# A change to a kernel

A Trainium2 kernel in Tile. Each change is traced through the code before it is run; then its result is given, and at the end why.

## The inputs

From the reference program:

~~~python
kernel_name = 'mk_perceiver_d1_seqx_r2_0d6eca'
~~~

The reference program's inputs, by name, type and shape:

~~~text
x: float32 [1, 256, 512]
ctx_1024: float32 [1, 25088, 512]
L0_xattn_Wq: float32 [512, 512]
L0_xattn_bq: float32 [512]
L0_xattn_Wk: float32 [512, 512]
L0_xattn_bk: float32 [512]
L0_xattn_Wv: float32 [512, 512]
L0_xattn_bv: float32 [512]
L0_attn_w_in: float32 [1536, 512]
L0_attn_kernel_offsets: float32 [16, 16]
L0_attn_kernel_amplitudes: float32 [16, 16]
L0_attn_kernel_sharpness: float32 [16, 16]
L0_ffn_Wg: float32 [512, 8]
L0_ffn_W1: float32 [8, 512, 1024]
L0_ffn_W2: float32 [8, 512, 1024]
L0_ffn_W3: float32 [8, 1024, 512]
~~~

## The kernel

This version passes the check below. Parts that the changes do not touch are left out, as marked.

~~~python
from contextlib import ExitStack
import concourse.bass as bass
import concourse.tile as tile
from concourse import mybir
from concourse._compat import with_exitstack
F32 = mybir.dt.float32
F32R = mybir.dt.float32r
AF = mybir.ActivationFunctionType
ALU = mybir.AluOpType
AX = mybir.AxisListType
PSUM = bass.MemoryType.PSUM
DRAM = bass.MemoryType.DRAM
D = 512
NTOK = 256
NQ = 128
NH = 8
NK = 12544
CB = 512
E = 8
HID = 1024
CAPS = (192, 128, 128, 128, 64, 64, 64, 64)
NT = E + 1
ORDER = (0, 4, 1, 5, 2, 6, 3, 7)
NM = 256
SAFE = 2.0**60
NBLK = 29
LEAD = 11
AHEAD = 8
FIRST = 4
AH = 16
HD = 32
XSCALE = 0.125
ASCALE = 1.0 / (HD ** 0.5)
EPS = 1e-5
def bias_ap(rep, h, p, p2, by_query, more):
    o, base = {0: (1, 127), 1: (0, 128), -1: (0, 127)}[p - p2]
    row = rep[2 * h + o, 0, :]
    part, free = ([1, 128], [255, 128]) if by_query else ([255, 128], [1, 128])
    return bass.AP(tensor=row.tensor, offset=row.offset + base, ap=[part, *more, free])
def rank_top(nc, pool, lg, tri, mask):
    shape = [128, lg.shape[1], E, E]
    mine = lg.unsqueeze(3).broadcast_to(shape)
    other = lg.unsqueeze(2).broadcast_to(shape)
    gt = pool.tile(shape, F32, name="ggt", bufs=2)
    nc.vector.tensor_tensor(gt, other, mine, ALU.is_gt)
    eq = pool.tile(shape, F32, name="geq", bufs=2)
    nc.vector.tensor_tensor(eq, other, mine, ALU.is_equal)
    nc.vector.tensor_mul(eq, eq, tri.unsqueeze(1).broadcast_to(shape))
    nc.vector.tensor_add(gt, gt, eq)
    rank = pool.tile(shape[:3], F32, name="grank", bufs=2)
    nc.vector.reduce_sum(rank, gt, axis=AX.X)
    nc.vector.tensor_scalar(mask, rank, 1.5, None, ALU.is_lt)
def combine(nc, pool, lg, mask, comb):
    nm = pool.tile([128, 1], F32, name="gnm", bufs=2)
    nc.vector.tensor_reduce(nm, lg, AX.X, ALU.max, negate=True)
    em = pool.tile([128, E], F32, name="gem", bufs=2)
    nc.scalar.activation(em, lg, AF.Exp, bias=nm)
    nc.vector.tensor_mul(em, em, mask)
    sm = pool.tile([128, 1], F32, name="gsm2", bufs=2)
    nc.vector.reduce_sum(sm, em, axis=AX.X)
    nc.vector.reciprocal(sm, sm)
    nc.vector.tensor_scalar(comb, em, sm, None, ALU.mult)
@with_exitstack
def perceiver_kernel(
    ctx: ExitStack,
    tc: tile.TileContext,
    x, ctxT, wqT, wkT, wvT, bq, bk, bv,
    winT, toff, tamp, tsh, wg, w1, w2, w3,
    ident_d, ii_d, sel_d, rel_d, tri_d, lt_d, iota_d, caps_d,
    out,
):
    nc = tc.nc
    out_v = out.rearrange("(i p) c -> i p c", p=2)
    const = ctx.enter_context(tc.tile_pool(name="const", bufs=1))
    fast = ExitStack()
    small = fast.enter_context(tc.tile_pool(name="small", bufs=4))
    dram = ctx.enter_context(tc.tile_pool(name="dram", bufs=2, space=DRAM))
    psp = fast.enter_context(tc.tile_pool(name="psp", bufs=4, space=PSUM))
    aux = {"pool": None, "tag": "av"}
    rawp = fast.enter_context(tc.tile_pool(name="raw", bufs=8))
    attn = ExitStack()
    blk = attn.enter_context(tc.tile_pool(name="blk", bufs=NBLK, side="right"))
    def ps_tile(tag, shape=(128, 512)):
        if tag == "pt":
            tag = aux["tag"]
        pool = aux["pool"]
        if tag in ("pj", "av"):
            pool, tag = psp, "pj"
        return pool.tile(list(shape), F32, tag=tag, name=f"ps_{tag}")
    def raw_tile(dt=F32, shape=(128, 512)):
        return rawp.tile(list(shape), dt, tag="raw", name="raw")
    def blk_tile(shape=(128, 2, 512), dt=F32R):
        return blk.tile(list(shape), dt, tag="blk", name="blk")
    def r32(ap):
        return ap.bitcast(F32)
    def split(hi, lo, src, eng_hi=None, eng_lo=None):
        (eng_hi or nc.scalar.copy)(hi, src)
        (eng_lo or nc.vector).tensor_sub(lo, src, r32(hi))
    def split_pair(src, eng_hi=None, eng_lo=None):
        t = blk_tile()
        split(t[:, 0, :], t[:, 1, :], src, eng_hi, eng_lo)
        return t[:, 0, :], t[:, 1, :]
    def mm3(ps, lhs, rhs, nk):
        for k in range(nk):
            mm3_step(ps, lhs(k), rhs(k), k == 0, k == nk - 1)
    def mm3_step(ps, lhs, rhs, start, stop):
        (lh, ll), (rh, rl) = lhs, rhs
        for i, (a, b) in enumerate(((lh, rh), (lh, rl), (ll, rh))):
            nc.tensor.matmul(ps, a, b, start=start and i == 0, stop=stop and i == 2)
    tri = const.tile([128, E, E], F32, name="tri")
    lt = const.tile([128, 128], F32R, name="lt")
    ones_r = const.tile([128, 128], F32R, name="ones_r")
    iota = const.tile([128, CAPS[0]], F32, name="iota")
    caps = const.tile([128, E], F32, name="caps")
    wg_sb = const.tile([128, 4, E], F32, name="wg_sb")
    ones = const.tile([128, 128], F32, name="ones")
    nc.vector.memset(ones, 1.0)
    bad = const.tile([128, 3], F32, name="bad")
    flag = const.tile([128, 2 + E], mybir.dt.int32, name="flag")
    left = const.tile([128, 2, E], F32, name="left")
    mhalf = const.tile([128, 1], F32, name="mhalf")
    nc.vector.memset(mhalf, -0.5)
    def ln_stats(st, src, c):
        nc.vector.bn_stats(st[:, c, :], src[:, c * 128 : c * 128 + 128])
    def layernorm(dst, src, st=None, eng=None):
        if st is None:
            st = small.tile([128, 4, nc.vector.BN_STATS_DIM], F32, name="ln_st")
            for c in range(4):
                ln_stats(st, src, c)
        mv = small.tile([128, nc.vector.BN_AGGR_DIM], F32, name="ln_mv")
        nc.vector.bn_aggr(mv, st)
        ve = small.tile([128, 1], F32, name="ln_ve")
        nc.vector.tensor_scalar(ve, mv[:, 1:2], EPS, None, ALU.add)
        rs = small.tile([128, 1], F32, name="ln_rs")
        nc.gpsimd.tensor_tensor(rs, ve, mhalf, ALU.pow)
        (eng or nc.vector).tensor_scalar(dst, src, mv[:, 0:1], rs, ALU.subtract, ALU.mult)
    def turn4(src, tag="pt"):
        pt = ps_tile(tag, (128, 4, 128))
        for c in range(4):
            nc.tensor.transpose(pt[:, c, :], src[:, c * 128 : (c + 1) * 128], ident)
        return pt
    blocks = [(p, t0, min(CB, NK - t0)) for p in range(2) for t0 in range(0, NK, CB)]
    NB = len(blocks)
    xraw = {}
    cx = {}
    def load_chunk(b, c):
        p, t0, n = blocks[b]
        r = raw_tile()
        nc.sync.dma_start(out=r[:, :n], in_=ctxT[p, c * 128 : (c + 1) * 128, t0 : t0 + n])
        xraw[b, c] = r
    def csplit(b, c, *engs):
        n = blocks[b][2]
        r = xraw.pop((b, c))
        t = blk_tile()
        h, l = t[:, 0, :n], t[:, 1, :n]
        split(h, l, r[:, :n], *engs)
        cx[b, c] = (h, l)
    wraw = {}
    def load_w(nm, src, c):
        wraw[nm, c] = raw_tile()
        nc.sync.dma_start(out=wraw[nm, c], in_=src[c * 128 : (c + 1) * 128, :])
    warm = const.tile([128, 1], F32, name="warm")
# ... lines 163 to 166 left out
    bk_sb = const.tile([128, 4], F32, name="bk_sb")
    nc.sync.dma_start(out=bk_sb, in_=bk)
    x1 = const.tile([128, 2, D], F32, name="x1")
    nc.sync.dma_start(out=x1, in_=x.rearrange("(i p) c -> i p c", p=2))
    ident = const.tile([128, 128], F32, name="ident")
    nc.sync.dma_start(out=ident, in_=ident_d)
    bq_sb = const.tile([128, 4], F32, name="bq_sb")
    nc.sync.dma_start(out=bq_sb, in_=bq)
    ii = const.tile([128, 64], F32, name="ii")
    nc.sync.dma_start(out=ii, in_=ii_d)
    with ExitStack() as xs:
        aux["pool"] = xs.enter_context(tc.tile_pool(name="pss", bufs=1, space=PSUM))
        wp = xs.enter_context(tc.tile_pool(name="xw", bufs=1))
        pp = xs.enter_context(tc.tile_pool(name="pp", bufs=2))
        qd = wp.tile([128, 2, NH, 2, NQ], F32R, name="qd")
# ... lines 182 to 186 left out
        def row_half(g):
            return slice(64 * g, 64 * g + 64)
        def unit_k(b, j):
            n = blocks[b][2]
            s = slice(j * 128, j * 128 + 128)
            ps = ps_tile("pj")
            mm3(ps[:, :n], lambda k: (wk[k][0][:, s], wk[k][1][:, s]), lambda k: cx[b, k], 4)
            return lambda: k_done(ps, b, j)
        def k_done(ps, b, j):
            n = blocks[b][2]
            t = blk_tile()
            for g in range(2):
                r, o = row_half(g), row_half(1 - g)
                bias = bk_sb[r, j : j + 1]
                nc.scalar.activation(t[r, g, :n], ps[r, :n], AF.Identity, bias=bias)
                nc.vector.scalar_tensor_tensor(
                    t[o, g, :n], ps[r, :n], bias, r32(t[r, g, :n]), ALU.add, ALU.subtract
                )
            kt[b, j] = t
        def v_step(ps, b, i, k):
            s = slice(i * 128, i * 128 + 128)
            mm3_step(ps, (cx[b, k][0][:, s], cx[b, k][1][:, s]), wv[k], k == 0, k == 3)
        def v_done(ps, b, i):
            t = blk_tile((128, NH, 2, 64))
            psv = ps.rearrange("t (h d) -> t h d", h=NH)
            split(t[:, :, 0, :], t[:, :, 1, :], psv)
            vt[b, i] = t
        def unit_v(b, i):
            ps = ps_tile("pj")
            for k in range(4):
                v_step(ps, b, i, k)
            return lambda: v_done(ps, b, i)
        def units(b):
            nch = blocks[b][2] // 128
            return [lambda j=j: unit_k(b, j) for j in range(4)] + [
                lambda i=i: unit_v(b, i) for i in range(nch)
            ]
        vps = [ps_tile("pj") for i in range(4)]
# ... lines 225 to 227 left out
        def start_turn():
            for p in range(2):
                layernorm(xn[:, p, :], x1[:, p, :])
            for c in range(4):
                wq[c] = split_pair(wraw["q", c], nc.scalar.copy, nc.gpsimd)
                load_w("k", wkT, c)
            for p in range(2):
                s = slice(p * 128, p * 128 + 128)
                split(xh[:, :, s], xl[:, :, s], turn4(xn[:, p, :], "s"))
# ... lines 237 to 246 left out
        for j in range(4):
            wk[j] = split_pair(wraw["k", j], nc.scalar.copy, nc.gpsimd)
            load_chunk(1, j)
            s = slice(j * 128, j * 128 + 128)
            ps = ps_tile("pj", (128, NTOK))
            mm3(
                ps,
                lambda k: (wq[k][0][:, s], wq[k][1][:, s]),
                lambda k: (xh[:, k, :], xl[:, k, :]),
                4,
            )
            for g in range(2):
# ... lines 259 to 266 left out
                nc.vector.tensor_copy(q[o, :, 0, :], r32(q[r, :, 0, :]))
                nc.scalar.copy(q[o, :, 1, :], r32(q[r, :, 1, :]))
        bv_sb = raw_tile()
        nc.sync.dma_start(out=bv_sb, in_=bv.partition_broadcast(128))
        nc.gpsimd.tensor_add(x1, x1, bv_sb.unsqueeze(1).broadcast_to([128, 2, D]))
        bias_dram = dram.tile([AH, 2, 256], F32, name="bias_dram", bufs=1)
        xf_dram = dram.tile([128, 4, NTOK], F32, name="xf_dram", bufs=1)
        bias_rep = dram.tile([AH * 2, 128, 256], F32, name="bias_rep", bufs=1)
        def tisa():
            rel = raw_tile()
            nc.sync.dma_start(out=rel, in_=rel_d.partition_broadcast(128))
            sel = small.tile([128, 2, AH], F32, name="sel", bufs=1)
            nc.sync.dma_start(out=sel, in_=sel_d)
            prm = small.tile([128, 3, 2], F32, name="prm", bufs=1)
            for i, t in enumerate((toff, tamp, tsh)):
                nc.sync.dma_start(
                    out=prm[:, i, :], in_=t.rearrange("(t h) k -> (h k) t", t=2)
                )
            return rel, sel, prm
        def tisa_t(st, t):
            rel, sel, prm = st
            nsh = small.tile([128, 1], F32, name="nsh")
# ... lines 289 to 296 left out
            am = small.tile([128, AH], F32, name="am")
            nc.vector.tensor_scalar(am, sel[:, t, :], prm[:, 1, t : t + 1], None, ALU.mult)
            return am, diff
        def tisa_end(parts):
            psb = ps_tile("av", (AH, 512))
            for t in range(2):
                nc.tensor.matmul(psb, *parts[t], start=(t == 0), stop=(t == 1))
            bsb = raw_tile()[:AH, :]
            bm = small.tile([AH, 1], F32, name="bm", bufs=1)
            nc.vector.reduce_max(bm, psb, axis=AX.X)
            nc.vector.tensor_scalar(bsb, psb, bm, None, ALU.subtract)
            nc.gpsimd.dma_start(out=bias_dram.rearrange("h o m -> h (o m)"), in_=bsb)
        def tisa_rep(h):
            r = raw_tile().rearrange("p (o m) -> p o m", o=2)
            nc.sync.dma_start(out=r, in_=bias_dram[h].partition_broadcast(128))
            nc.sync.dma_start(
                out=bias_rep[2 * h : 2 * h + 2].rearrange("o p m -> p o m"), in_=r
            )
# ... lines 315 to 317 left out
        def first(b):
            return blocks[b][1] == 0
        mxs = {}
        def key_max(b, j):
            p = blocks[b][0]
            if j == 0:
                mxs[p] = small.tile([128, NH], F32, name="mx", bufs=2)
# ... lines 325 to 335 left out
        def set_shift(p, mx):
            pt = ps_tile("av", (NH, NQ))
            nc.tensor.transpose(pt, mx, ident)
            m8 = small.tile([NH, NQ], F32, name="m8", bufs=1)
            m1 = small.tile([NH, 1], F32, name="m1", bufs=1)
            nc.vector.reduce_max(m1, pt, axis=AX.X)
            nc.vector.tensor_scalar(m8, ones[:NH, :], m1, -XSCALE, ALU.mult, ALU.mult)
            ps = ps_tile("av", (128, NH))
            nc.tensor.matmul(ps, m8, ident[:NH, :NH], start=True, stop=True)
            shift[p] = wp.tile([128, NH], F32, name=f"shift{p}")
            nc.vector.tensor_copy(shift[p], ps)
        def scores(b, j):
            nch = blocks[b][2] // 128
            return exps(b, j, score(b, j, ps_tile("s", (128, 4, 2, 2, NQ))[:, :nch])())
        def score(b, j, ps):
# ... lines 351 to 361 left out
            def done():
                e = pp.tile([128, 4, 2, NQ], F32, name="e")
                lo = pp.tile([128, 4, 2, NQ], F32, name="slo", bufs=1)
                nc.scalar.copy(lo[:, :nch], ps[:, :, :, 1, :])
                nc.vector.tensor_add(e[:, :nch], lo[:, :nch], ps[:, :, :, 0, :])
                return e
            return done
        def exps(b, j, e):
            p, t0, n = blocks[b]
            for g in range(2):
                ev = e[:, : n // 128, g, :]
                nc.scalar.activation(
                    ev, ev, AF.Exp, bias=shift[p][:, 2 * j + g : 2 * j + g + 1], scale=XSCALE
                )
            return e
        def halves(b, j, e):
            p, t0, n = blocks[b]
            nch = n // 128
            t = pp.tile([128, 4, 2, 2, NQ], F32R, name="ptt")
            split(t[:, :nch, :, 0, :], t[:, :nch, :, 1, :], e[:, :nch])
            e = e.rearrange("t i h q -> t i (h q)")
            if first(b) and j == 0:
                lacc[p] = wp.tile([128, NH, NQ], F32, name="lacc")
            l = lacc[p][:, 2 * j : 2 * j + 2, :].rearrange("t h q -> t (h q)")
            u = e[:, 0:2, :]
            if nch == 4:
                u = pp.tile([128, 2, 2 * NQ], F32, name="lsum", bufs=1)
# ... lines 389 to 411 left out
        def add_up(b, j, ps):
            p = blocks[b][0]
            if first(b):
                if j == 0:
                    acc[p] = wp.tile([128, 4, 2, 2 * NQ], F32, name="acc")
                nc.scalar.copy(acc[p][:, j], ps)
            else:
                nc.vector.tensor_add(acc[p][:, j], acc[p][:, j], ps)
        lsum = {}
        stats = {}
        def before(p, j, eng):
            a = acc[p][:, j, :, :NQ]
            eng.tensor_add(a, a, acc[p][:, j, :, NQ:])
        def key_sums(p, j):
            if j == 0:
                lsum[p] = small.tile([128, NH], F32, name="lsm", bufs=2)
            ps = ps_tile("av", (128, 2))
            for g in range(2):
                nc.tensor.matmul(
                    ps[:, g : g + 1], lacc[p][:, 2 * j + g, :], ones[:, 0:1],
                    start=True, stop=True,
                )
            nc.vector.tensor_copy(lsum[p][:, 2 * j : 2 * j + 2], ps)
        def finish(p, j):
            if j == 0:
                stats[p] = small.tile([128, 4, nc.vector.BN_STATS_DIM], F32, name="st", bufs=2)
            ps = ps_tile("av", (128, 128))
            for g in range(2):
                nc.tensor.matmul(
                    ps[:, 64 * g : 64 * g + 64], acc[p][:, j, g, :NQ], ii,
                    start=True, stop=True,
                )
            rl = small.tile([128, 2], F32, name="rl")
            nc.vector.reciprocal(rl, lsum[p][:, 2 * j : 2 * j + 2])
            t = small.tile([128, 2, 64], F32, name="afin0", bufs=2)
            nc.vector.tensor_mul(
                t, ps.rearrange("q (h d) -> q h d", h=2),
                rl.unsqueeze(2).broadcast_to([128, 2, 64]),
            )
            xs_ = x1[:, p, 128 * j : 128 * j + 128]
            nc.vector.tensor_add(xs_, xs_, t.rearrange("q h d -> q (h d)"))
            ln_stats(stats[p], x1[:, p, :], j)
        def in_range(p):
            ok = small.tile([128, NH], F32, name="ok")
            nc.vector.tensor_scalar(ok, lsum[p], SAFE, None, ALU.is_le)
            nc.vector.scalar_tensor_tensor(
                ok, lsum[p], 1.0 / SAFE, ok, ALU.is_ge, ALU.mult
            )
            nc.vector.reduce_sum(bad[:, p : p + 1], ok, axis=AX.X)
        wi = {}
        wi_raw = {}
        sa = {}
        def load_wi(i):
            g, c = divmod(i, 4)
            wi_raw[i] = raw_tile()
            e0 = (0, 2 * D, D)[g]
            nc.sync.dma_start(
                out=wi_raw[i], in_=winT[c * 128 : (c + 1) * 128, e0 : e0 + D]
            )
        def split_wi(i):
            wi[i] = split_pair(
                wi_raw.pop(i), nc.scalar.copy, nc.gpsimd
            )
        def load_bias(i):
            bt = blk_tile((128, 2, 2, 2, 128), F32)
            for p2 in range(2):
                for p in range(2):
                    src = bias_ap(bias_rep, 2 * i, p, p2, False, [[2 * 128 * 256, 2]])
                    nc.sync.dma_start(out=bt[:, :, p2, p, :], in_=src)
            sa["bt", i] = bt
        def sa_norm(p):
            if p == 0:
                sa["xn"] = blk_tile(dt=F32)
            layernorm(sa["xn"][:, p, :], x1[:, p, :], stats[p])
        def sa_turn(p):
            if p == 0:
                sa["xh"] = blk_tile((128, 4, NTOK))
                sa["xl"] = blk_tile((128, 4, NTOK))
            s = slice(p * 128, p * 128 + 128)
            split(sa["xh"][:, :, s], sa["xl"][:, :, s], turn4(sa["xn"][:, p, :]))
        def sa_v(p):
            s = slice(p * 128, p * 128 + 128)
            ps = ps_tile("pj")
            mm3(ps, lambda k: (sa["xh"][:, k, s], sa["xl"][:, k, s]), lambda k: wi[8 + k], 4)
            nc.scalar.copy(sa["v", p][:, :, :HD], ps.rearrange("t (h d) -> t h d", h=AH))
        def sa_ones():
            for p in range(2):
                sa["v", p] = blk_tile((128, AH, 2 * HD), F32)
                nc.gpsimd.memset(sa["v", p][:, :, HD:], 1.0)
        def sa_kq(j, g):
            s = slice(j * 128, j * 128 + 128)
            ps = ps_tile("pj", (128, NTOK))
            mm3(
                ps,
                lambda k: (wi[4 * g + k][0][:, s], wi[4 * g + k][1][:, s]),
                lambda k: (sa["xh"][:, k, :], sa["xl"][:, k, :]),
                4,
            )
            t = blk_tile((128, 4, NTOK))
            f = ASCALE if g else 1.0
            def rows(i):
                return slice(32 * i, 32 * i + 32)
            for i in range(4):
                o = [c for c in range(4) if c != i]
                lo, hi = (o[1], o[0]) if g else (o[0], o[1])
                nc.scalar.mul(t[rows(i), i, :], ps[rows(i), :], f)
                if j > 0 and g == 0:
                    nc.gpsimd.tensor_copy(t[rows(hi), i, :], r32(t[rows(i), i, :]))
                else:
                    nc.scalar.mul(t[rows(hi), i, :], ps[rows(i), :], f)
                nc.vector.scalar_tensor_tensor(
                    t[rows(lo), i, :], ps[rows(i), :], f, r32(t[rows(i), i, :]),
                    ALU.mult, ALU.subtract,
                )
                if i == 3:
                    nc.vector.tensor_copy(t[rows(o[2]), i, :], r32(t[rows(lo), i, :]))
            sa[g, j] = t
        extra = {}
        def at(b, h, f, *a):
            extra.setdefault((b, h), []).append((f, a))
        def tail_consts():
            nc.sync.dma_start(out=tri, in_=tri_d.partition_broadcast(128))
            r = raw_tile()
            nc.sync.dma_start(out=r[:, :128], in_=lt_d)
            nc.vector.tensor_copy(lt, r[:, :128])
            nc.vector.tensor_copy(ones_r, ones)
            nc.sync.dma_start(out=iota, in_=iota_d.partition_broadcast(128))
            nc.sync.dma_start(out=caps, in_=caps_d.partition_broadcast(128))
            nc.sync.dma_start(out=wg_sb, in_=wg.rearrange("(c p) e -> p c e", p=128))
        at(1, 0, tail_consts)
        st = {}
        at(0, 2, lambda: st.update(r=tisa()))
        at(1, 1, lambda: st.update(a=tisa_t(st["r"], 0)))
        at(1, 2, lambda: st.update(b=tisa_t(st["r"], 1)))
        at(1, 3, lambda: tisa_end((st["a"], st["b"])))
        for h in range(AH):
            at(3 + h, 3, tisa_rep, h)
        half = NB // 2
        for j in range(4):
            at(half - 1, (2, 2, 3, 3)[j], key_max, half, j)
        for j in range(4):
            at(half, 0, lambda j=j: (before(0, j, nc.vector), key_sums(0, j), finish(0, j)))
        at(half, 1, in_range, 0)
        at(NB - 2, 0, sa_norm, 0)
        at(NB - 2, 1, sa_turn, 0)
        for i in range(8):
            at(NB - 4 + i // 4, i % 4, load_wi, i)
            at(NB - 3 + i // 4, i % 4, split_wi, i)
            if i < 4:
                at(NB - 2, i, load_wi, 8 + i)
        at(NB - 2, 3, sa_ones)
        for j in range(4):
            unit_k(0, j)()
            csplit(1, j, nc.scalar.copy, nc.gpsimd)
            if j > 1:
                key_max(0, j - 2)
        for c in range(4):
            load_chunk(2, c)
        ahead = units(1)
        for i in range(3):
            f = ahead.pop(0)()
            if i < 2:
                key_max(0, 2 + i)
            f()
        pend = None
        evac = []
        for b in range(NB - 1):
            todo = ahead if b == 0 else units(b + 1)
            for j in range(4):
                e = scores(b, j)
                for f in evac:
                    f()
                evac = []
                if b + 2 < NB:
                    for c in ((0,), (1, 2), (3,), ())[j]:
                        csplit(b + 2, c, nc.scalar.copy, nc.gpsimd)
                if b + 3 < NB:
                    load_chunk(b + 3, j)
# ... lines 590 to 592 left out
                t = halves(b, j, e)
                add = attend(*pend) if pend is not None else None
                for f in u:
                    f()
                if add is not None:
                    add_up(*pend[:2], add)
                for f, a in extra.get((b, j), ()):
                    f(*a)
                evac = [f() for f in now[1:]]
                pend = (b, j, t)
            for c in range(4):
                cx.pop((b, c), None)
        b = NB - 1
        n = blocks[b][2] // 128
        es_, ts = {}, {}
        ps = {}
        def scores_last(j):
            if j % 2 == 0:
                ps[0] = ps_tile("s", (128, 4, 2, 2, NQ))
            return score(b, j, ps[0][:, 2 * (j % 2) : 2 * (j % 2) + n])
        engines = {mybir.EngineType.Activation, mybir.EngineType.DVE}
        with tc.manual_schedule(engines=engines):
            for j in range(2):
                es_[j] = scores_last(j)
            for f in evac:
                f()
            for j in range(2):
                es_[j] = es_[j]()
            for j in range(6):
                if j < 4:
                    e = exps(b, j, es_.pop(j))
                    ts[j] = halves(b, j, e)
                    before(1, j, nc.gpsimd)
                if j == 0:
                    add_up(*pend[:2], attend(*pend))
                    for i in range(2, 4):
                        es_[i] = scores_last(i)
                if j < 2:
                    es_[j + 2] = es_[j + 2]()
                if 0 < j < 5:
                    pa = attend(b, j - 1, ts.pop(j - 1))
                    a = acc[1][:, j - 1, :, :NQ]
                    for i in range(2):
                        nc.vector.tensor_add(a, a, pa[:, :, i * NQ : i * NQ + NQ])
                    key_sums(1, j - 1)
                if 2 <= j:
                    split_wi(6 + j)
                if j > 1:
                    finish(1, j - 2)
            sa_norm(1)
            sa_turn(1)
        for i in range(8):
            load_bias(i)
        for g in range(2):
            sa_kq(0, g)
        sa_v(0)
        in_range(1)
    with ExitStack() as es:
        aux["pool"] = es.enter_context(tc.tile_pool(name="pst", bufs=2, space=PSUM))
        aux["tag"] = "turn"
        mp = es.enter_context(tc.tile_pool(name="moe", bufs=1))
        seq = []
        for i in range(E + 1):
            if i < E:
                seq += [
                    (ORDER[i], n, c, g) for g in range(2) for n in (1, 2) for c in range(2)
                ]
            if i > 0:
                seq += [(ORDER[i - 1], 3, c, 0) for c in range(4)]
        wts = {}
        wrawq = []
        ids = {}
        mw = {}
        state = {"loaded": 0, "split": 0}
        def wload(n):
            for r, m, c, g in seq[state["loaded"] : state["loaded"] + n]:
                if r not in ids:
                    ids[r] = nc.values_load(
                        flag[0:1, 2 + r : 3 + r], engines=[mybir.EngineType.SP],
                        min_val=0, max_val=E - 1,
                    )
                src = {1: w1, 2: w2, 3: w3}[m]
                src = src[bass.ds(ids[r], 1), c * 256 : c * 256 + 256, g * 512 : g * 512 + 512]
                t = mw["raw"].tile([128, 2, 512], F32, name="wraw")
                src = src.rearrange("e (k p) d -> p (e k) d", p=128)
                nc.sync.dma_start(out=t, in_=src)
                wrawq.append(t)
            state["loaded"] += n
        def wsplit(n):
            for r, m, c, g in seq[state["split"] : state["split"] + n]:
                src = wrawq.pop(0)
                t = mw["split"].tile([128, 2, 2, 512], F32R, name="wsplit")
                hi, lo = t[:, 0], t[:, 1]
                i = state["split"]
                (nc.scalar.copy if i % 4 else nc.vector.tensor_copy)(hi, src)
                for k, eng in enumerate((nc.vector if i % 6 == 5 else nc.gpsimd, nc.vector)):
                    eng.tensor_sub(lo[:, k, :], src[:, k, :], r32(hi[:, k, :]))
                    wts[r, m, 2 * c + k, g] = hi[:, k, :], lo[:, k, :]
                state["split"] += 1
                wload(1)
        xf = mp.tile([128, 4, NTOK], F32, name="xf")
        lg = mp.tile([128, 2, E], F32, name="glg")
        mask = mp.tile([128, 2, E], F32R, name="mask")
        slot = mp.tile([128, 2, E], F32, name="slot")
        comb = mp.tile([128, 2, E], F32, name="comb")
        combr = mp.tile([128, 2, E], F32, name="combr")
        perm = mp.tile([128, E, E], F32, name="perm")
        slotr = mp.tile([128, 2, E], F32, name="slotr")
        sel = mp.tile([128, 2, NT, 128], F32R, name="gsel")
        selT = mp.tile([128, NT, 2, 128], F32R, name="selT")
        rls = mp.tile([128, 4, 2, 4], F32, name="rls")
        xs = {}
        def route_norm():
# ... lines 706 to 708 left out
            mv = small.tile([128, 2, nc.vector.BN_AGGR_DIM], F32, name="rt_mv", bufs=1)
            for p in range(2):
                nc.vector.bn_aggr(mv[:, p], sa["st"][:, p])
            ve = small.tile([128, 2], F32, name="rt_ve", bufs=1)
            nc.vector.tensor_scalar(ve, mv[:, :, 1], EPS, None, ALU.add)
            rs = small.tile([128, 2], F32, name="rt_rs", bufs=1)
# ... lines 715 to 720 left out
        def route_turn(p):
            pt = turn4(xs["n", p])
            nc.scalar.copy(xf[:, :, p * 128 : p * 128 + 128], pt)
        def route_split(p):
            split(xs["h", p], xs["l", p], xs["n", p], None, nc.gpsimd)
        def route_rank(p):
# ... lines 727 to 732 left out
            lgT = small.tile([E, 128], F32, name="lgT", bufs=2)
            nc.scalar.copy(lgT, ps)
            ps = ps_tile("pt", (128, E))
            nc.tensor.transpose(ps, lgT, ident[:E, :E])
            nc.vector.tensor_copy(lg[:, p, :], ps)
            rank_top(nc, small, lg[:, p : p + 1, :], tri, mask[:, p : p + 1, :])
        def by_rank(dst, src):
            shape = [128, 2, E, E]
            t = small.tile(shape, F32, name="byr", bufs=1)
            nc.vector.tensor_mul(
                t, perm.unsqueeze(1).broadcast_to(shape), src.unsqueeze(2).broadcast_to(shape)
            )
            nc.vector.reduce_sum(dst, t, axis=AX.X)
        def route_order():
# ... lines 747 to 749 left out
            key = small.tile([128, E], F32, name="key", bufs=1)
# ... lines 751 to 760 left out
            ge = small.tile(shape, F32, name="kge", bufs=1)
# ... lines 762 to 765 left out
            pos = small.tile([128, E], F32, name="pos", bufs=1)
# ... lines 767 to 778 left out
        def stacked(q):
            return q >= 4
        def rank(q):
            return q if q < E else 0
        def route_sel(q):
            for p in range(2):
                slots, out_ = iota[:, :128], sel[:, p, q, :]
                if stacked(q):
                    o = 128 if q == E else 0
                    slots = iota[:, o : o + 64].unsqueeze(1).broadcast_to([128, 2, 64])
                    out_ = out_.rearrange("t (a s) -> t a s", a=2)
                nc.vector.tensor_scalar(
                    out_, slots, slotr[:, p, rank(q) : rank(q) + 1], None, ALU.is_equal
                )
        def route_comb(p):
            combine(nc, small, lg[:, p, :], r32(mask[:, p, :]), comb[:, p, :])
        def route_left():
            cape = small.tile([128, E], F32, name="cape", bufs=1)
            t = small.tile([128, E, E], F32, name="kge", bufs=1)
# ... lines 798 to 802 left out
            over = small.tile([128, 2, E], F32, name="over", bufs=1)
# ... lines 804 to 807 left out
            big = small.tile([128, 2], F32, name="gbig", bufs=1)
            nc.vector.tensor_reduce(big[:, 0:1], over, AX.XY, ALU.add)
            ok = small.tile([128, 2 * AH], F32, name="aok", bufs=1)
            sums = rls.rearrange("t g p h -> t (g p h)")
            nc.vector.tensor_scalar(ok, sums, SAFE, None, ALU.is_le)
            nc.vector.scalar_tensor_tensor(ok, sums, 1.0 / SAFE, ok, ALU.is_ge, ALU.mult)
            nc.vector.reduce_sum(bad[:, 2:3], ok, axis=AX.X)
            nc.vector.reduce_sum(big[:, 1:2], bad, axis=AX.X)
            nc.vector.tensor_scalar(
                big[:, 1:2], big[:, 1:2], -1.0, 2.0 * (NH + AH), ALU.mult, ALU.add
            )
            nc.vector.tensor_add(big[:, 0:1], big[:, 0:1], big[:, 1:2])
            tot = ps_tile("pt", (128, 2))
            nc.tensor.matmul(tot, ones, big, start=True, stop=True)
            nc.vector.tensor_copy(flag[:, 0:2], tot)
            nc.sync.dma_start(out=xf_dram, in_=xf)
        with tc.tile_pool(name="sal", bufs=6) as lp:
            po = {}
            def logits(h):
                j, i = divmod(h, 4)
                r = slice(0, 128 if i == 3 else 96)
                ps = ps_tile("s", (128, 2, NTOK))
                for c in range(2):
                    nc.tensor.matmul(
                        ps[:, c, :], sa[0, j][r, i, c * 128 : c * 128 + 128], sa[1, j][r, i, :],
                        start=True, stop=True,
                    )
                e = lp.tile([128, 2, NTOK], F32, name="lg")
                bt = sa["bt", h // 2][:, h % 2].rearrange("m c a q -> m c (a q)")
                nc.vector.tensor_add(e, ps, bt)
                nc.scalar.activation(e, e, AF.Exp)
                return e
            def values(h, e, p):
                if h % 4 == 0 and p == 0:
                    po[h // 4] = ps_tile("av" if h else "turn", (128, 2, 4, 2 * HD))
                for c in range(2):
                    nc.tensor.matmul(
                        po[h // 4][:, p, h % 4, :], e[:, c, p * 128 : p * 128 + 128],
                        sa["v", c][:, h, :], start=(c == 0), stop=(c == 1),
                    )
            def sa_done(g):
                ps = po.pop(g)
                rl = rls[:, g]
                nc.vector.reciprocal(rl, ps[:, :, :, HD])
                t = lp.tile([128, 2, 4, HD], F32, name="afin", bufs=2)
                nc.vector.tensor_mul(
                    t, ps[:, :, :, :HD], rl.unsqueeze(3).broadcast_to([128, 2, 4, HD])
                )
                xs_ = x1[:, :, 128 * g : 128 * g + 128]
                nc.vector.tensor_add(xs_, xs_, t.rearrange("q p h d -> q p (h d)"))
                for p in range(2):
                    ln_stats(sa["st"][:, p], x1[:, p, :], g)
            sa["st"] = small.tile([128, 2, 4, nc.vector.BN_STATS_DIM], F32, name="st2", bufs=1)
            es_ = {}
            for h in range(AH):
                es_[h] = logits(h)
                if h == 0:
                    sa_v(1)
                if h % 4 == 0 and h < 12:
                    for g in range(2):
                        sa_kq(h // 4 + 1, g)
                if h > 1:
                    for p in range(2):
                        values(h - 2, es_[h - 2], p)
                if h % 4 == 3 and h > 3:
                    sa_done(h // 4 - 1)
            with tc.high_priority(300):
                for h in (14, 15):
                    for p in range(2):
                        values(h, es_[h], p)
                sa_done(3)
                route_norm()
                for p in range(2):
                    route_turn(p)
        attn.close()
        for k, n in (("h", 2), ("raw", LEAD), ("split", AHEAD)):
            mw[k] = es.enter_context(tc.tile_pool(name=f"w{k}", bufs=n, side="right"))
        xp = es.enter_context(tc.tile_pool(name="xg", bufs=1))
        hp = es.enter_context(tc.tile_pool(name="hp", bufs=4))
        with tc.high_priority(300):
            for p in range(2):
                route_rank(p)
            route_order()
            wload(LEAD)
            for p in range(2):
                route_split(p)
            for q in range(2):
                route_sel(q)
        sa.clear()
        xg = {}
        def gather(q0, n, tags, m=128):
            t = xp.tile([128, 4, n, 2, m], F32R, name=f"xg{q0}")
            for c in range(4):
                ps = ps_tile(tags[c % len(tags)], (128, 2, n, m))
                for i in range(2):
                    for p in range(2):
                        nc.tensor.matmul(
                            ps[:, i], xs["hl"[i], p][:, c * 128 : (c + 1) * 128],
                            sel[:, p, q0 : q0 + n, :m], start=(p == 0), stop=(p == 1),
                        )
                (nc.vector.tensor_copy if c % 2 else nc.scalar.copy)(
                    t[:, c].rearrange("d n i s -> d i n s"), ps
                )
            for q in range(n):
                xg[q0 + q] = [t[:, c, q].rearrange("d i s -> d (i s)") for c in range(4)]
        def gather_rest():
            t = xp.tile([128, 4, 2, 64], F32R, name="xgx")
            ps = ps_tile("pt", (128, 4, 64))
            for c in range(4):
                for p in range(2):
                    nc.tensor.matmul(
                        ps[:, c, :], xs["n", p][:, c * 128 : (c + 1) * 128],
                        r32(sel[:, p, E, :64]), start=(p == 0), stop=(p == 1),
                    )
            split(t[:, :, 0, :], t[:, :, 1, :], ps)
            xg[E] = [t[:, c].rearrange("d i s -> d (i s)") for c in range(4)]
        def tiles(r):
            return [0, E] if r == 0 else [r]
        def product(ps, x, w, q, start, stop):
            if not stacked(q):
                return mm3_step(ps, (x[:, :128], x[:, 128:]), w, start, stop)
            for i in range(2):
                nc.tensor.matmul(ps, x, w[i], start=start and i == 0, stop=stop and i == 1)
        def scatter_prep(q):
            ps = ps_tile("pt", (128, 2, 128))
            for p in range(2):
                nc.tensor.transpose(ps[:, p, :], r32(sel[:, p, q, :]), ident)
            nc.scalar.copy(selT[:, q], ps)
        hs = {}
        def up(r, g, mid):
# ... lines 938 to 949 left out
            for q in tiles(r):
                sl = hp.tile([128, 512], F32, name="sl")
                if stacked(q):
                    u = hp.tile([64, 512], F32, name="su", bufs=1)
                    sl = sl[:64, :]
                    for d, n in ((sl, 1), (u, 2)):
                        nc.scalar.copy(d, pss[q, n][64:, :])
                        nc.vector.tensor_add(d, d, pss[q, n][:64, :])
                    nc.scalar.activation(sl, sl, AF.Silu)
# ... lines 959 to 963 left out
        def turn(r, g):
            for q in tiles(r):
# ... lines 966 to 974 left out
                else:
                    hb = mw["h"].tile([128, 4, 2, n], F32R, name="hb")
# ... lines 977 to 990 left out
            def done(cols=(slice(0, 512),)):
                for q in tiles(r):
                    hs[q, "y"] = raw_tile(F32R), raw_tile(F32R)
                    for c in cols:
                        split(*[y[:, c] for y in hs[q, "y"]], pss[q][:, c])
            return done
        def scatter(r, c=slice(0, 512)):
            for p in range(2):
                ps = ps_tile("av", (128, c.stop - c.start))
                for n, q in enumerate(tiles(r)):
                    for i in range(2):
                        nc.tensor.matmul(
                            ps, selT[:, q, p, :], hs[q, "y"][i][:, c],
                            start=(n + i == 0), stop=(n == len(tiles(r)) - 1 and i == 1),
                        )
                xc = x1[:, p, c]
# ... lines 1007 to 1020 left out
        gather(4, 4, tags, 64)
        engines = {mybir.EngineType.Activation, mybir.EngineType.DVE, mybir.EngineType.Pool}
        with tc.manual_schedule(engines=engines):
            was = []
            for r in ORDER:
                up(r, 0, [lambda g=g: turn(was[-1], g) for g in range(2)] if was else [route_left])
                up(r, 1, [lambda: scatter(was[-2])] if len(was) > 1 else [])
                for q in tiles(r):
                    scatter_prep(q)
                if was and r != ORDER[-1]:
                    down(was[-1])()
                was.append(r)
            last = [lambda g=g: turn(was[-1], g) for g in range(2)]
            done = down(was[-2], {1: last[:1], 5: last[1:]})
            end = down(was[-1])
# ... lines 1036 to 1042 left out
    fast.close()
    most = 128 * (2 * NH + 2 * AH)
    n_bad = nc.values_load(flag[0:1, 0:1], min_val=0, max_val=most + 128 * 2 * E)
    with tc.If(n_bad > 0):
        general_path(
            tc, x, ctxT, wqT, wkT, wvT, bq_sb, bk_sb, bv, winT, wg_sb, w1, w2, w3,
# ... lines 1049 to 1053 left out
):
    nc = tc.nc
    with ExitStack() as st:
        wp = st.enter_context(tc.tile_pool(name="gw", bufs=1))
        tp = st.enter_context(tc.tile_pool(name="gt", bufs=2))
        psp = st.enter_context(tc.tile_pool(name="gps", bufs=2, space=PSUM))
        def ps_tile(tag, shape):
            return psp.tile(list(shape), F32, tag=tag, name=f"g_{tag}")
        def load_w(tag, src, nk):
            t = wp.tile([128, nk, src.shape[-1]], F32, tag=tag, name=f"g{tag}")
            nc.sync.dma_start(out=t, in_=src.rearrange("(c p) e -> p c e", p=128))
            return t
        def mm(ps, lhs, rhs, nk):
            for k in range(nk):
                nc.tensor.matmul(ps, lhs(k), rhs(k), start=(k == 0), stop=(k == nk - 1))
        mhalf = wp.tile([128, 1], F32, name="gmhalf")
        nc.vector.memset(mhalf, -0.5)
        xn = wp.tile([128, 2, D], F32, name="gxn")
        xT = wp.tile([128, 4, NTOK], F32, name="gxT")
        def norm_turn():
            for p in range(2):
                bs = tp.tile([128, nc.vector.BN_STATS_DIM], F32, name="gbs")
                nc.vector.bn_stats(bs, x1[:, p, :])
                mv = tp.tile([128, nc.vector.BN_AGGR_DIM], F32, name="gmv")
                nc.vector.bn_aggr(mv, bs)
                rs = tp.tile([128, 2], F32, name="grs")
# ... lines 1080 to 1090 left out
        with tc.If(n_out > 0):
            nc.sync.dma_start(out=x1, in_=x.rearrange("(i p) c -> i p c", p=2))
            norm_turn()
            bv_sb = wp.tile([128, D], F32, name="gbv")
# ... lines 1095 to 1097 left out
            qT = wp.tile([128, 4, NTOK], F32, name="gq")
            for j in range(4):
                s = slice(j * 128, j * 128 + 128)
                ps = ps_tile("a", (128, NTOK))
                mm(ps, lambda k: wq[:, k, s], lambda k: xT[:, k, :], 4)
                nc.vector.tensor_scalar(qT[:, j, :], ps, bq_sb[:, j : j + 1], None, ALU.add)
            m = wp.tile([128, NH], F32, name="gm")
            l = wp.tile([128, NH], F32, name="gl")
            o = wp.tile([128, NH, 64], F32, name="go")
            for p in range(2):
# ... lines 1108 to 1110 left out
                with tc.For_i(0, NK // NM, 1) as blk:
                    cx = tp.tile([128, 4, NM], F32, name="gcx")
# ... lines 1113 to 1116 left out
                    kT = tp.tile([128, 4, NM], F32, name="gk")
                    for j in range(4):
                        s = slice(j * 128, j * 128 + 128)
                        ps = ps_tile("a", (128, NM))
                        mm(ps, lambda k: wk[:, k, s], lambda k: cx[:, k, :], 4)
                        nc.vector.tensor_scalar(kT[:, j, :], ps, bk_sb[:, j : j + 1], None, ALU.add)
                    v = tp.tile([128, 2, D], F32, name="gv")
                    for i in range(2):
                        ps = ps_tile("a", (128, D))
                        mm(ps, lambda k: cx[:, k, i * 128 : i * 128 + 128], lambda k: wv[:, k, :], 4)
                        nc.scalar.copy(v[:, i, :], ps)
                    for h in range(NH):
                        r = slice(64 * (h % 2), 64 * (h % 2) + 64)
# ... lines 1130 to 1135 left out
                        t = tp.tile([128, 4], F32, name="gsm")
# ... lines 1137 to 1143 left out
                        e = tp.tile([128, NM], F32, name="ge")
# ... lines 1145 to 1153 left out
                        eT = tp.tile([128, 2, NQ], F32, name="geT")
                        nc.scalar.copy(eT, pt)
                        pa = ps_tile("s", (128, 64))
                        mm(pa, lambda k: eT[:, k, :], lambda k: v[:, k, h * 64 : h * 64 + 64], 2)
                        nc.vector.scalar_tensor_tensor(
                            o[:, h, :], o[:, h, :], t[:, 2:3], pa, ALU.mult, ALU.add
# ... lines 1160 to 1165 left out
            kT = wp.tile([128, 4, NTOK], F32, name="gk2")
            for j in range(4):
                s = slice(j * 128, j * 128 + 128)
                for dst, w, f in ((kT, wi[0], 1.0), (qT, wi[2], ASCALE)):
                    ps = ps_tile("a", (128, NTOK))
                    mm(ps, lambda k: w[:, k, s], lambda k: xT[:, k, :], 4)
                    nc.scalar.mul(dst[:, j, :], ps, f)
            v = wp.tile([128, 2, D], F32, name="gv2")
            for i in range(2):
                ps = ps_tile("a", (128, D))
                mm(ps, lambda k: xT[:, k, i * 128 : i * 128 + 128], lambda k: wi[1][:, k, :], 4)
                nc.scalar.copy(v[:, i, :], ps)
            for p in range(2):
                for h in range(AH):
                    bt = tp.tile([128, 2, 128], F32, name="gbt")
# ... lines 1181 to 1190 left out
                    e = tp.tile([128, NTOK], F32, name="ge")
                    nc.vector.tensor_add(e, ps, bt.rearrange("q a m -> q (a m)"))
                    t = tp.tile([128, 4], F32, name="gsm")
# ... lines 1194 to 1199 left out
                    eT = tp.tile([128, 2, 128], F32, name="geT")
                    nc.scalar.copy(eT, pt)
                    hs = slice(h * HD, h * HD + HD)
                    pa = ps_tile("s", (128, HD))
                    mm(pa, lambda k: eT[:, k, :], lambda k: v[:, k, hs], 2)
                    nc.vector.scalar_tensor_tensor(
                        x1[:, p, hs], pa, t[:, 1:2], x1[:, p, hs], ALU.mult, ALU.add
                    )
            norm_turn()
            lg = wp.tile([128, 2, E], F32, name="glg")
            for p in range(2):
                ps = ps_tile("s", (128, E))
                mm(ps, lambda k: xT[:, k, p * 128 : p * 128 + 128], lambda k: wg_sb[:, k, :], 4)
                nc.vector.tensor_copy(lg[:, p, :], ps)
            mask = wp.tile([128, 2, E], F32, name="gmask")
# ... lines 1215 to 1217 left out
        for e in range(E):
            a1, a2, a3 = load_w("a", w1[e], 4), load_w("b", w2[e], 4), load_w("c", w3[e], 8)
            hT = tp.tile([128, 8, NTOK], F32, name="ghT", bufs=1)
            for j in range(8):
                s = slice(j * 128, j * 128 + 128)
                ph, pg = ps_tile("a", (128, NTOK)), ps_tile("s", (128, NTOK))
                mm(ph, lambda k: a1[:, k, s], lambda k: xT[:, k, :], 4)
                mm(pg, lambda k: a2[:, k, s], lambda k: xT[:, k, :], 4)
                nc.scalar.activation(hT[:, j, :], ph, AF.Silu)
                nc.vector.tensor_mul(hT[:, j, :], hT[:, j, :], pg)
            for p in range(2):
                ps = ps_tile("t", (128, D))
                mm(ps, lambda k: hT[:, k, p * 128 : p * 128 + 128], lambda k: a3[:, k, :], 8)
                nc.vector.scalar_tensor_tensor(
                    x1[:, p, :], ps, left[:, p, e : e + 1], x1[:, p, :], ALU.mult, ALU.add
                )
        nc.sync.dma_start(out=out_v, in_=x1)
def _layouts(inputs):
# ... lines 1236 to 1240 left out
    for o in range(2):
        r[o] = 2 * np.arange(256) + o - 255
    sel = np.zeros((128, 2, AH), np.float32)
    for t in range(2):
        for i in range(128):
# ... lines 1246 to 1275 left out
def kernel(**inputs):
# ... lines 1277 to 1281 left out
    for name, a in _layouts(inputs).items():
        arrays[f"in_{name}"] = a
        args.append(
            nc.dram_tensor(f"in_{name}", a.shape, mybir.dt.from_np(a.dtype), kind="ExternalInput").ap()
        )
    out = nc.dram_tensor("out_0", (NTOK, D), F32, kind="ExternalOutput").ap()
    with tile.TileContext(nc) as tc:
        perceiver_kernel(tc, *args, out)
    r = run_bass_kernel_spmd(nc, [arrays], core_ids=[0])
    return np.asarray(r.results[0]["out_0"]).reshape(1, NTOK, D)
~~~

## The check

Each version is built for the chip and then run in the instruction-level simulator with its race detector on. The run must end, and the outputs must be finite and agree with the reference within bounds. A version can fail by a data race, a semaphore race, a deadlock, NaN or inf, wrong values, a read of memory that it has not written, or a refusal by the build. The simulator fills memory that was never written with NaN and refuses most reads of bytes that still belong to an earlier tile. Tile gives a tile its slot at its first write; tiles of one tag take their slots in the order in which the code first writes them, while other ready work may be reordered; a deadlock over slots is found when the kernel is built.

## Change 1, to the kernel above

~~~diff
--- before.py
+++ after.py
@@ -27,6 +27,7 @@
 LEAD = 11
 AHEAD = 8
 FIRST = 4
+KQA = 2
 AH = 16
 HD = 32
 XSCALE = 0.125
@@ -493,7 +494,8 @@
             s = slice(p * 128, p * 128 + 128)
             ps = ps_tile("pj")
             mm3(ps, lambda k: (sa["xh"][:, k, s], sa["xl"][:, k, s]), lambda k: wi[8 + k], 4)
-            nc.scalar.copy(sa["v", p][:, :, :HD], ps.rearrange("t (h d) -> t h d", h=AH))
+            ps = ps.rearrange("t (h d) -> t h d", h=AH)
+            return lambda: nc.scalar.copy(sa["v", p][:, :, :HD], ps)
         def sa_ones():
             for p in range(2):
                 sa["v", p] = blk_tile((128, AH, 2 * HD), F32)
@@ -508,10 +510,11 @@
                 4,
             )
             t = blk_tile((128, 4, NTOK))
+            sa[g, j] = t
             f = ASCALE if g else 1.0
             def rows(i):
                 return slice(32 * i, 32 * i + 32)
-            for i in range(4):
+            def evac(i):
                 o = [c for c in range(4) if c != i]
                 lo, hi = (o[1], o[0]) if g else (o[0], o[1])
                 nc.scalar.mul(t[rows(i), i, :], ps[rows(i), :], f)
@@ -525,7 +528,7 @@
                 )
                 if i == 3:
                     nc.vector.tensor_copy(t[rows(o[2]), i, :], r32(t[rows(lo), i, :]))
-            sa[g, j] = t
+            return evac
         extra = {}
         def at(b, h, f, *a):
             extra.setdefault((b, h), []).append((f, a))
@@ -639,13 +642,13 @@
                     split_wi(6 + j)
                 if j > 1:
                     finish(1, j - 2)
+            v0 = sa_v(0)
             sa_norm(1)
             sa_turn(1)
+            v0()
         for i in range(8):
             load_bias(i)
-        for g in range(2):
-            sa_kq(0, g)
-        sa_v(0)
+        kq = {(0, g): sa_kq(0, g) for g in range(2)}
         in_range(1)
     with ExitStack() as es:
         aux["pool"] = es.enter_context(tc.tile_pool(name="pst", bufs=2, space=PSUM))
@@ -859,18 +862,27 @@
                     ln_stats(sa["st"][:, p], x1[:, p, :], g)
             sa["st"] = small.tile([128, 2, 4, nc.vector.BN_STATS_DIM], F32, name="st2", bufs=1)
             es_ = {}
-            for h in range(AH):
-                es_[h] = logits(h)
-                if h == 0:
-                    sa_v(1)
-                if h % 4 == 0 and h < 12:
-                    for g in range(2):
-                        sa_kq(h // 4 + 1, g)
-                if h > 1:
-                    for p in range(2):
-                        values(h - 2, es_[h - 2], p)
-                if h % 4 == 3 and h > 3:
-                    sa_done(h // 4 - 1)
+            def kq_part(h):
+                for g in range(2):
+                    if h < AH:
+                        kq[h // 4, g](h % 4)
+            engines = {mybir.EngineType.Activation, mybir.EngineType.DVE, mybir.EngineType.Pool}
+            with tc.manual_schedule(engines=engines):
+                for h in range(KQA):
+                    kq_part(h)
+                for h in range(AH):
+                    if h % 4 == 0 and h < 12:
+                        for g in range(2):
+                            kq[h // 4 + 1, g] = sa_kq(h // 4 + 1, g)
+                    kq_part(h + KQA)
+                    es_[h] = logits(h)
+                    if h == 0:
+                        sa_v(1)()
+                    if h > 1:
+                        for p in range(2):
+                            values(h - 2, es_[h - 2], p)
+                    if h % 4 == 2 and h > 3:
+                        sa_done(h // 4 - 1)
             with tc.high_priority(300):
                 for h in (14, 15):
                     for p in range(2):
~~~

### Trace

**Step 1. Hunks in order.**
- `KQA = 2`: new constant, a lead in heads.
- `sa_v`: still takes a `pj` PSUM tile and issues twelve matmuls. The ACT copy into `sa["v", p]` is now a returned closure.
- `sa_kq`: still takes a `pj` tile and a `blk` tile. The four-trip evacuation becomes `evac(i)`, which is returned, and `sa[g, j] = t` moves up.
- Tail of the first scope: `v0 = sa_v(0)` goes before `sa_norm(1)`, with `v0()` after `sa_turn(1)`. `kq` holds the evacuations for j = 0.
- Second scope: the head loop sits in a manual schedule for ACT, DVE and Pool. `kq_part` spreads the evacuations, and `sa_done(0..2)` runs one head earlier.

**Step 2. Does the moved `sa_v(0)` read anything unwritten?** It reads `sa["xh"][:, k, s]` with s = 0:128, which `sa_turn(0)` wrote at block NB-2. It reads `wi[8 + k]`, that is `wi[8..11]`. `split_wi(6 + j)` runs for j = 2..5 and covers 8..11, all before `v0 = sa_v(0)`. The ones columns of `sa["v", 0]` come from `sa_ones` at (NB-2, 3). `sa_turn(1)` later writes columns 128:256 of `xh`, disjoint from that read. Its `turn4` takes a `pj` tile while v0's is open, so two of the four are in use. This place closes.

**Step 3. Names.** `kq` is built in the function body, and `kq_part` reads the same name. `kq[h // 4, g]` has j first, and so does `{(0, g): ...}`. Each `evac` closes over its own `t`, `ps`, `f`, `rows`, `g` and `j`, since each call has its own frame. In `sa_v` the rearranged `ps` is bound before the lambda is called. At h = 14 and 15, `kq_part(16)` and `kq_part(17)` do nothing because of `if h < AH`. Operands of the ops are unchanged. GpSimd still only copies SBUF to SBUF.

**Step 4. Is each part of `t` evacuated before `logits` reads it?** `logits(h)` reads `sa[0, j][r, i]` and `sa[1, j][r, i]` with i = h % 4. For h = 0, `kq_part(0)` ran in the prologue. For h = 5, `kq_part(5)` ran at h = 3. For h = 15, `kq_part(15)` ran at h = 13. `kq[1, g]` is created at h = 0 and first used by `kq_part(4)` at h = 2. Every read follows its write in the code.

**Step 5. `blk` slots, 29.** At h = 0 the live tiles are `wi` 12, `xh` and `xl` 2, `v` 2, `bt` 8 and the j = 0 pair 2, which is 26. The j = 1 pair is first written at h = 2 and would make 28. `wi[8..11]` end with `sa_v(1)`. The j = 2 pair starts at h = 6, with `wi` 8 + 2 + 2 + at most 8 `bt` + 6 = 26. SBUF slots are sufficient.

**Step 6. `pj` slots in PSUM.** `psp` has `bufs=4`, and `ps_tile` sends both `"pj"` and `"av"` to tag `pj`. Each tile fills one bank, so there are four slots. Previously each `sa_kq` tile was read out in the same call. How long does it live now? Its last readers are those of `evac(3)`: the `nc.scalar.mul` calls that read `ps[rows(i), :]`, and the DVE subtract.

By hand:
- First scope: `kq = {(0, g): sa_kq(0, g) ...}` writes two `pj` tiles, K00 and K01. None of their evacuations is issued there.
- Prologue: `kq_part(0)` and `kq_part(1)` run `evac(0)` and `evac(1)` on both. Parts 2 and 3 are outstanding, so both are still held.
- h = 0: `h % 4 == 0 and h < 12` holds, so `sa_kq(1, 0)` and `sa_kq(1, 1)` write K10 and K11. Four slots are held.
- h = 0: `kq_part(2)` runs `evac(2)` on K00 and K01. Part 3 is outstanding.
- h = 0: `logits(0)` uses tag `s` in the other pool.
- h = 0: `sa_v(1)()` calls `ps_tile("pj")`. This is a fifth live tile.

**Step 7. Can anything free a slot before that fifth tile needs it?** K00 and K01 are freed only after `evac(3)`, which comes from `kq_part(h + KQA)` at h = 1. K10 and K11 are freed only after `kq_part(7)` at h = 5. Both come later in the code than `sa_v(1)()`.

ACT is in `engines` of `tc.manual_schedule`, so its instructions keep the written order. The ACT copy from `sa_v(1)()`, `nc.scalar.copy(sa["v", p][:, :, :HD], ps)`, therefore stands in front of every `evac(3)` multiply of h = 1. That copy waits for the matmuls of `sa_v(1)`, those wait for a `pj` slot, the slot waits for `evac(3)`'s reads, and the ACT reads among them stand behind the copy. The cycle is closed.

**Step 8. Could reordering on PE avoid it?** PE is not in `engines`, so its ready work may move. If `sa_v(1)` were written before K11, the slots would suffice. However, tiles of one tag get their first writes in code order, and K10 and K11 are written before the `sa_v(1)` tile. Delaying K11 only delays the fifth tile too. Could earlier tiles also hold slots? v0's tile and the `turn4` tile have their readers issued inside the first scope. They free up but give no fifth slot.

**Step 9. Remaining places.** At h = 8, K20, K21, `po[1]`, K30 and K31 also make five. There K20 is freed by `kq_part(11)` at h = 9, and nothing on the ordered engines needs K31 until `kq_part(12)` at h = 10, so no cycle follows by itself. `sa_done(0)` at h = 6 follows `values(3)` at h = 5, and at h = 6 `po[1]` coexists with K20 and K21 only. `sa_done(2)` at h = 14 follows `values(11)` at h = 13. `sa_done(3)` is unchanged.

**Step 10. Hidden lines.** The omitted parts of `route_norm`, `attend`, `score` and others do not touch these `pj` tiles between h = 0 and h = 1. The cycle rests on printed lines.

**Step 11. Weighing.** One fault was found, at the first head, and it depends on no timing: five open `pj` tiles for four slots, with the releasing ACT reads behind the copy that needs the fifth. No race or wrong value can be met earlier, because slot allocation happens while the kernel is built. The forecast is a deadlock over PSUM slots reported at the build. The remaining doubt is only how strictly the manual schedule holds ACT to the written order.

Verdict before the run: it deadlocks (chance of passing: 4 in 100).

### Result

The version deadlocked.

~~~text
DeadlockException: Deadlock detected!
Tile ps_pj_14892 (needed by I-14893, InstMatmult from kernel.py::110) is waiting for a slot of tag 'pj' of pool 'psp' (bufs=4); all of that tag's slots are held by ps_pj_14782, ps_pj_14796, ps_pj_14852, ps_pj_14866.
If the tiles on a line above must be live at the same time, raise bufs= for their tag or give some of them another tag.
  line 1300, in kernel: with tile.TileContext(nc) as tc:
~~~

## Trying a fix

Steps 6 and 7 found it: `ps_pj_14892`, likely the tile of `sa_v(1)`, needs a fifth slot of `pj`, `bufs=4`. The four holders named match K00, K01, K10 and K11. The repair must open and copy out `sa_v(1)` before both j = 1 calls of `sa_kq`.

~~~diff
--- before.py
+++ after.py
@@ -872,4 +872,6 @@
                     kq_part(h)
                 for h in range(AH):
+                    if h == 0:
+                        sa_v(1)()
                     if h % 4 == 0 and h < 12:
                         for g in range(2):
@@ -877,6 +879,4 @@
                     kq_part(h + KQA)
                     es_[h] = logits(h)
-                    if h == 0:
-                        sa_v(1)()
                     if h > 1:
                         for p in range(2):
~~~

With K00 and K01 open, `sa_v(1)` takes a third slot, and its ACT copy frees it without waiting for any later tile. K10 and K11 then fit, and `evac(3)` at h = 1 can run. The remaining risk is h = 8, where K31 waits as a fifth tile. K20 is released at h = 9, before K31's first reader at h = 10, so no cycle is expected. The `blk` count stays below 29. Chance of passing: 86 in 100.

The patched version passed the check.

The pass confirms that the new order builds and runs in the simulator; it was not run on a chip. The patch cures the fault. In ACT order the `sa_v(1)` copy now precedes `evac(2)`, so those reads can no longer run ahead of it. Step 9's five tiles at h = 8 remain and deadlocked nothing. "before both j = 1 calls" is more than a repair needs: after one such call, `sa_v(1)` is still only the fourth tile.

## Why change 1 failed

A slot comes free after its tile's last reader, and tiles of one tag are first written in code order. When all slots are held, at least one releasing reader must therefore be able to run before the work that needs the next tile; on an engine held to written order, a reader written behind that engine's own first instruction that needs that tile cannot. The first rule is Tile's, and the written order comes from `tc.manual_schedule`. Before the change `sa_kq` issued all four evacuation trips in its own call, and `sa_v(1)` came before both j = 1 calls, so no `sa_kq` tile opened before `sa_v(1)` had a read behind its copy. The change deferred those trips and also put the j = 1 calls ahead of `sa_v(1)`.

On a chip. The build stops while the instructions are being ordered, so no program exists and nothing reaches a chip.

The trace in hindsight. The forecast was right, and by the real cause. Steps 6 and 7 decided it and hold. The doubt left in step 11, how strictly the manual schedule holds ACT to written order, is settled by the result as far as this case needs. Step 9 closed its five tiles at h = 8 as no cycle. The failing version did not get through its build, so it could not test that. The patched version keeps the same five tiles there and passed, which bears the step out.

To carry over. When a change defers the evacuation of PSUM tiles and fixes the order of the engine that evacuates them, count the open tiles of that tag at each new first write. Where the count exceeds the slots, check that enough releasing reads can run before the first instruction that needs the waiting tile; on an engine held to written order they must be written ahead of that engine's own first instruction that needs it. Other slots may be released later, as that of `po[1]` is at h = 10.
